# A change to a kernel

A Trainium2 kernel in Tile for eight cores. Each change is traced through the code before it is run; then its result is given, and at the end why.

## The inputs

From the reference program:

~~~python
kernel_name = 'mk_macaron_d2_jaxref_r4_6ea76e'
~~~

The reference program's inputs, by name, type and shape, before any split over the cores:

~~~text
L0_attn_x: bfloat16 [8, 1024, 256]
L0_attn_w_qkv: bfloat16 [256, 768]
L0_attn_w_out: bfloat16 [256, 256]
L0_attn_b_out: bfloat16 [256]
L0_ffn_Wr: bfloat16 [256, 8]
L0_ffn_br: bfloat16 [8]
L0_ffn_W_up: bfloat16 [4, 256, 682]
L0_ffn_b_up: bfloat16 [4, 682]
L0_ffn_W_down: bfloat16 [8, 682, 256]
L0_ffn_b_down: bfloat16 [8, 256]
L1_attn_ln_gamma: bfloat16 [256]
L1_attn_ln_beta: bfloat16 [256]
L1_attn_in_proj_w: bfloat16 [1024, 256]
L1_attn_conv_w: bfloat16 [512, 1, 4]
L1_attn_conv_b: bfloat16 [512]
L1_attn_x_proj_w: bfloat16 [96, 512]
L1_attn_dt_proj_w: bfloat16 [512, 64]
L1_attn_dt_proj_b: bfloat16 [512]
L1_attn_A_log: bfloat16 [512, 16]
L1_attn_D: bfloat16 [512]
L1_attn_out_proj_w: bfloat16 [256, 512]
L1_ffn_W_r: bfloat16 [256, 256]
L1_ffn_W_k: bfloat16 [256, 256]
L1_ffn_W_v: bfloat16 [256, 256]
L1_ffn_mu_r: bfloat16 [256]
L1_ffn_mu_k: bfloat16 [256]
~~~

## The kernel

This version passes the check below. Parts that the changes do not touch are left out, as marked.

~~~python
import concourse.bass as bass
from concourse import mybir
from concourse.masks import make_identity
from concourse.kernels.custom_comms.mesh import tile_mesh_allgather_device, tile_mesh_alltoall_device
F = mybir.dt.float32
B = mybir.dt.bfloat16
ALU = mybir.AluOpType
ACT = mybir.ActivationFunctionType
AX = mybir.AxisListType
GROUPS = [list(range(8))]
NT, D, E, FF = 8, 256, 8, 682
BIG = 3.0e38
LIMIT = 3600.0
FT, BT = 52.0, 24.0
KF = [128, 128, 128, 128, 128, 42]
def input_shard_spec():
    return {"L0_attn_x": (("core_a", "core_b", "hbm"), None, None)}
def run(gen):
    for _ in gen:
        pass
class Stream:
    def __init__(self, gen, total):
        self.gen, self.total, self.t, self.done = gen, total, 0.0, False
    def step(self):
        try:
            self.t += next(self.gen)
        except StopIteration:
            self.done = True
def weave(*streams, until=None):
    while True:
        live = [s for s in streams if not s.done]
        if not live or (until is not None and until.done):
            return
        min(live, key=lambda s: s.t / s.total).step()
class K:
    def __init__(self, tc, ins, outs, pools):
        self.tc, self.nc, self.ins, self.outs = tc, tc.nc, ins, outs
        self.cp, self.wp, self.ps, self.dp = pools
    def const(self, shape, dt, name):
        return self.cp.tile(shape, dt, name=name, tag=name)
    def work(self, shape, dt, tag, bufs=2):
        return self.wp.tile(shape, dt, name=tag, tag=tag, bufs=bufs)
    def pconst(self, shape, dt, name):
        return self.pp.tile(shape, dt, name=name, tag=name, bufs=1)
    def pwork(self, shape, dt, tag, bufs=2):
        return self.pp.tile(shape, dt, name=tag, tag=tag, bufs=bufs)
    def mm(self, shape=(128, 512), dt=F, tag="mm"):
        return self.ps.tile(list(shape), dt, name=tag, tag=tag, bufs=2)
    def ring(self, pool, *tags, bufs=1):
        n = [0]
        def alloc(shape=(128, 512), dt=F):
            n[0] += 1
            t = tags[n[0] % len(tags)]
            return pool.tile(list(shape), dt, name=t, tag=t, bufs=bufs)
        return alloc
# ... lines 56 to 68 left out
        self.ident = c([128, 128], B, "ident")
        make_identity(nc, self.ident[:])
        self.ones = c([128, 128], B, "ones")
# ... lines 72 to 103 left out
    def setup_late(self):
# ... lines 105 to 113 left out
        self.bo = pc([1, 2, D], B, "bo")
        nc.sync.dma_start(self.bo[:], ins["L0_attn_b_out"][:].unsqueeze(0).unsqueeze(0).to_broadcast([1, 2, D]))
        self.wnat = {}
        for nm, key, nb in (("L1_ffn_W_r", "wr", 2), ("L1_ffn_W_k", "wk", 2), ("L1_ffn_W_v", "wv", 2), ("L1_attn_in_proj_w", "win", 8)):
# ... lines 118 to 134 left out
        nc.gpsimd.memset(self.mask[:], BIG)
        nc.gpsimd.affine_select(self.mask[:], self.mask[:], pattern=[[1, 128]], compare_op=ALU.is_ge, fill=0.0, base=0, channel_multiplier=-1)
        self.mask2 = pc([128, 128], F, "cmask2")
        nc.gpsimd.memset(self.mask2[:], BIG)
        nc.gpsimd.affine_select(self.mask2[:], self.mask2[:], pattern=[[-1, 128]], compare_op=ALU.is_ge, fill=-BIG, base=0, channel_multiplier=1)
        self.nsel = pc([128, 4, 16], B, "nsel")
        nc.gpsimd.memset(self.nsel[:], 0.0)
# ... lines 142 to 144 left out
    def make_grid(self):
        nc = self.nc
        self.grid = self.const([128, 6, 15], F, "grid")
        g0 = self.grid[:, 0, :]
        nc.gpsimd.iota(g0, [[1, 15]], base=1, channel_multiplier=0, allow_small_or_imprecise_dtypes=True)
        for r in range(5, -1, -1):
            nc.vector.tensor_scalar(self.grid[:, r, :], g0, 16.0 ** -(r + 1), None, ALU.mult)
    def make_vec(self):
        nc = self.nc
        p = self.mm((128, 128), B)
        nc.tensor.transpose(p[:, 0:24], self.stage[0:24, :], self.ident[0:24, 0:24])
        self.bup = self.const([128, 24], F, "bup")
        nc.vector.tensor_copy(self.bup[:], p[:, 0:24])
    def make_vec_late(self):
        nc = self.nc
        p = self.mm((128, 128), B)
        nc.tensor.transpose(p[:, 0:44], self.stage2[0:44, :], self.ident[0:44, 0:44])
        self.vec = self.const([128, 44], F, "vec")
        nc.vector.tensor_copy(self.vec[:], p[:, 0:44])
    def v(self, nm, i):
        r = self.vrow[nm] + i
        return self.vec[:, r:r + 1]
    def setup_attn(self):
        nc, c = self.nc, self.pconst
        self.wq = c([128, 2, 16, 32], B, "wq")
        self.wk = c([128, 2, 16, 32], B, "wk")
        for w, o, s in ((self.wq, 0, 0.25), (self.wk, 256, 1.0)):
            nc.gpsimd.memset(w[:], 0.0)
            for k in range(2):
                nc.vector.tensor_scalar(w[:, k, :, 0:16], self.wqkv[:, k, o:o + 256].rearrange("p (h i) -> p h i", i=16), s, None, ALU.mult)
        self.V = c([128, NT, 16, 17], B, "V")
        nc.gpsimd.memset(self.V[:, :, :, 16:17], 1.0)
        self.kq = {}
    def tpose(self, dst, srcs, scale=None, eng="v"):
        nc = self.nc
        p = self.mm((128, 512), B)
        off, n = 0, srcs[0].shape[1]
        for s in srcs:
            m = s.shape[0]
            nc.tensor.transpose(p[0:n, off:off + m], s, self.ident[0:m, 0:m])
            off += m
        if scale is None:
            nc.vector.tensor_copy(dst, p[0:n, 0:off])
        else:
            for d_, sc in zip(dst, scale):
                nc.vector.tensor_scalar(d_, p[0:n, 0:off], sc, None, ALU.mult)
    def setup_l1(self):
        nc, c = self.nc, self.const
        om = c([128, 4], F, "om")
        r = self.vrow["L1_ffn_mu_r"]
        nc.vector.tensor_scalar(om[:], self.vec[:, r:r + 4], -1.0, 1.0, ALU.mult, ALU.add)
        self.rk = {}
        for key, o in (("wr", 0), ("wk", 2)):
            cur, prv = c([128, 2, D], B, key + "T"), c([128, 2, D], B, key + "Tp")
            for k in range(2):
                self.tpose((cur[:, k, :], prv[:, k, :]), [self.wnat[key][:, b, 128 * k:128 * k + 128] for b in range(2)],
                           scale=(self.vec[:, r + o + k:r + o + k + 1], om[:, o + k:o + k + 1]))
                yield 1.0
            self.rk[key] = (cur, prv)
        self.wvT = c([128, 2, D], B, "wvT")
        for k in range(2):
            self.tpose((self.wvT[:, k, :],), [self.wnat["wv"][:, b, 128 * k:128 * k + 128] for b in range(2)], scale=(0.25,))
            yield 0.6
        cw = c([128, 4, 4], F, "cw")
        nc.vector.tensor_copy(cw[:], self.convw[:])
        self.WcT = []
        for tap in range(4):
            t = c([128, 2, 512], B, f"WcT{tap}")
            sc = self.pwork([128, 4, D], B, "convs", 1)
            for b in range(4):
                nc.gpsimd.tensor_scalar(sc[:, b, :], self.wnat["win"][:, b, :], cw[:, b, tap:tap + 1], 1.0, ALU.mult, ALU.mult)
            yield 0.5
            for k in range(2):
                self.tpose(t[:, k, :], [sc[:, b, 128 * k:128 * k + 128] for b in range(4)])
                yield 0.6
            self.WcT.append(t)
        self.WzT = c([128, 2, 512], B, "WzT")
        for k in range(2):
            self.tpose(self.WzT[:, k, :], [self.wnat["win"][:, 4 + b, 128 * k:128 * k + 128] for b in range(4)])
            yield 0.6
        self.xpT = c([128, 4, 96], B, "xpT")
        for b in range(4):
            self.tpose(self.xpT[:, b, :], [self.wnat["xp"][:, 128 * b:128 * b + 128]])
            yield 0.6
# ... lines 229 to 236 left out
        nc.scalar.activation(self.A[:], self.alog[:], ACT.Exp)
        nc.vector.tensor_scalar(self.A[:], self.A[:], -1.0, None, ALU.mult)
        self.diagD = []
        for b in range(4):
            t = c([128, 128], B, f"diagD{b}")
            nc.vector.tensor_scalar(t[:], self.ident[:], self.v("L1_attn_D", b), None, ALU.mult)
            self.diagD.append(t)
    def stats(self, x, eps=1e-5):
        nc, n = self.nc, x.shape[1]
        mv = self.work([128, 4, 2], F, "mv", 6)
        sts = []
        for i in range(n):
            st = self.work([128, 6], F, "bnst", 4)
            nc.vector.bn_stats(st[:], x[:, i, :])
            sts.append(st)
        for i in range(n):
            nc.vector.bn_aggr(mv[:, i, :], sts[i][:])
        return mv, self.rsqrt(mv[:, 0:n, 1], eps)
    def rsqrt(self, var, eps):
        nc, n = self.nc, var.shape[1]
        ve = self.work([128, 4], F, "ve", 6)
        nc.gpsimd.tensor_scalar(ve[:, 0:n], var, 1.0, eps, ALU.mult, ALU.add)
        rs = self.work([128, 4], F, "rs", 6)
        nc.gpsimd.tensor_tensor(rs[:, 0:n], ve[:, 0:n], self.mhalf[:, 0:n], ALU.pow)
        return rs
    def normT(self, x, dst, ps, evac="v", lag=1.0):
        nc, n = self.nc, x.shape[1]
        mv, rs = self.stats(x)
        yield lag
        xn = self.work([128, 4, D], B, "xn", 3)
        for i in range(n):
            nc.vector.tensor_scalar(xn[:, i, :], x[:, i, :], mv[:, i, 0:1], rs[:, i:i + 1], ALU.subtract, ALU.mult)
        yield 1.0
        yield from self.tposeN(xn, dst, n, ps, evac)
    def tposeN(self, xn, dst, n, ps, evac="v"):
        nc = self.nc
        per = 2 if n <= 2 else 1
        for q in range(0, 2, per):
            p = ps((128, per, 128 * n), B)
            for k in range(per):
                for i in range(n):
                    nc.tensor.transpose(p[:, k, 128 * i:128 * i + 128], xn[:, i, 128 * (q + k):128 * (q + k) + 128], self.ident[:])
            if evac[q % len(evac)] == "a":
                nc.scalar.activation(dst[:, q:q + per, :], p[:], ACT.Copy)
            else:
                nc.vector.tensor_copy(dst[:, q:q + per, :], p[:])
            yield 1.0
    def scores(self, x, S, t0, xnT, ps, evac="av"):
# ... lines 285 to 290 left out
        lg = self.work([128, n, E], F, "slog")
        nc.vector.tensor_tensor(lg[:], p[:], self.br[:].unsqueeze(1).to_broadcast([128, n, E]), ALU.add)
        yield 1.0
        m = self.work([128, n], F, "smax")
# ... lines 295 to 302 left out
        rc = self.work([128, n], F, "srec")
# ... lines 304 to 306 left out
    def up(self, xnT, c, g, f, mid, ps):
# ... lines 308 to 313 left out
        else:
            t = self.mid5[g] if f == 5 else self.mp.tile([128, 512], B, name=f"mid{g}{f}", tag=f"mid{g}{f}", bufs=1)
# ... lines 316 to 319 left out
    def down_psum(self, t, g, mid, ps):
        nc = self.nc
        c, i = divmod(t, 4)
        p = ps()
        for f in range(6):
            nc.tensor.matmul(p[:], mid[c, g, f][:, 128 * i:128 * i + 128], self.Wd[:, 2 * g:2 * g + 2, f, :], start=(f == 0), stop=(f == 5))
            if f == 2:
                yield 0.8
        self.pd = p
    def Ytile(self):
        return self.pwork([128, E, D], B, "Yexp", self.ybufs)
    def down_store(self, Y, t, g, mid, ps, eng="a"):
        nc = self.nc
        yield from self.down_psum(t, g, mid, ps)
        p = self.pd
        dst = Y[:, 2 * g:2 * g + 2, :].rearrange("p e d -> p (e d)")
        if eng == "a":
            nc.scalar.activation(dst, p[:], ACT.Copy)
        else:
            nc.vector.tensor_copy(dst, p[:])
    def moe_early(self, xnT, mid, Y, ts, pu, pd):
        for g in range(5):
            for f in range(6):
                if g < 4:
                    self.up(xnT, 0, g, f, mid, pu)
                    yield 0.6
                if g > 0 and f % 2 == 1 and f // 2 < len(ts):
                    yield from self.down_store(Y[ts[f // 2]], ts[f // 2], g - 1, mid, pd)
                    yield 0.8
    def moe_up1(self, xnT, mid, pu):
        for g in range(4):
            for f in range(6):
                self.up(xnT, 1, g, f, mid, pu)
                yield 0.6
    def combine(self, t, Y, G, x, xo, ps, gated=False, engs="vvavpvap"):
        nc = self.nc
        if not gated:
            dg = self.work([128, E, 128], B, "dg", 2)
            for e in range(E):
                g = G[:, t, e:e + 1]
                if engs[e] == "p":
                    nc.gpsimd.tensor_scalar(dg[:, e, :], self.ident[:], g, 1.0, ALU.mult, ALU.mult)
                elif engs[e] == "a":
                    nc.scalar.activation(dg[:, e, :], self.ident[:], ACT.Copy, scale=g)
                else:
                    nc.vector.tensor_scalar(dg[:, e, :], self.ident[:], g, None, ALU.mult)
            yield 1.0
        p = ps((128, 256))
        for e in range(E):
            nc.tensor.matmul(p[:], self.ident[:] if gated else dg[:, e, :], Y[:, e, :], start=(e == 0), stop=(e == E - 1))
        yield 1.0
        nc.vector.tensor_tensor(xo, x, p[:], ALU.add)
    def down_gate(self, t, mid, G, x, xo, ps):
        nc = self.nc
        for g in range(4):
            yield from self.down_psum(t, g, mid, ps)
            p = self.pd
            for e in range(2):
                nc.vector.scalar_tensor_tensor(xo, p[:, 256 * e:256 * e + 256], G[:, t, 2 * g + e:2 * g + e + 1],
                                               x if g + e == 0 else xo, ALU.mult, ALU.add)
            yield 0.8
    def down_gated(self, Y, t, mid, G, ps):
        nc = self.nc
        for g in range(4):
            yield from self.down_psum(t, g, mid, ps)
            p = self.pd
            for e in range(2):
                nc.scalar.activation(Y[:, 2 * g + e, :], p[:, 256 * e:256 * e + 256], ACT.Copy, scale=G[:, t, 2 * g + e:2 * g + e + 1])
            yield 0.8
    def route(self, S, ps, out):
        nc, tc = self.nc, self.tc
        mine = self.work([128, E, NT], F, "a2a_in", 2)
        nc.vector.tensor_copy(mine[:], S[:].rearrange("p t e -> p e t"))
        sc = self.work([128, 8, NT], F, "a2a_out", 2)
        tile_mesh_alltoall_device(tc, sc[:], mine[:], replica_groups=GROUPS)
        s = sc[:].rearrange("p r t -> p (r t)")
        lo = self.work([128, 1], F, "lo", 2)
        nc.vector.memset(lo[:], 0.0)
        yield 2.6
        for r in range(6):
            cmp = self.work([128, 15, 64], B, "cmp", 1)
            nc.vector.scalar_tensor_tensor(cmp[:], s.unsqueeze(1).to_broadcast([128, 15, 64]), lo[:, 0:1],
                                           self.grid[:, r, :].unsqueeze(2).to_broadcast([128, 15, 64]), ALU.subtract, ALU.is_ge)
            cnt = self.work([128, 15], B, "cnt", 2)
            with nc.allow_low_precision("counts up to 64 are exact in bf16"):
                nc.vector.tensor_reduce(cnt[:], cmp[:], AX.X, ALU.add)
            yield 2.4
            p = ps((128, 15))
            nc.tensor.matmul(p[:], self.ones[:], cnt[:], start=True, stop=True)
            ge = self.work([128, 15], F, "ge", 2)
            j = self.work([128, 1], F, "jj", 2)
            nc.vector.tensor_scalar(ge[:], p[:], 1023.5, None, ALU.is_ge, ALU.add, accum_out=j[:])
            lo2 = self.work([128, 1], F, "lo", 2)
            nc.vector.scalar_tensor_tensor(lo2[:], j[:], 16.0 ** -(r + 1), lo[:], ALU.mult, ALU.add)
            lo = lo2
            yield 0.9
        thr = self.work([128, 8, 1], F, "thr", 2)
        tile_mesh_allgather_device(tc, thr[:], lo[:], "R p f -> S p R f", replica_groups=GROUPS)
        yield 1.2
        m = self.work([128, NT, E], F, "gmask", 2)
        nc.vector.tensor_tensor(m[:], S[:], thr[:].rearrange("p e o -> p (o e)").unsqueeze(1).to_broadcast([128, NT, E]), ALU.is_ge)
        G = self.work([128, NT, E], F, "G", 2)
        nc.vector.scalar_tensor_tensor(G[:], m[:], 0.5, S[:], ALU.mult, ALU.mult)
        out.append(G)
        yield 0.3
    def qkv(self, x, b, ps):
        nc = self.nc
        xnT = self.pwork([128, 2, 256], B, "xnT", 2)
        yield from self.normT(x, xnT[:], ps, "v")
        sq = []
        for g in range(4):
            p = ps((128, 2, 256))
            for a, w in enumerate((self.wq, self.wk)):
                for k in range(2):
                    nc.tensor.matmul(p[:, a, :], w[:, k, 4 * g:4 * g + 4, :], xnT[:, k, :], start=(k == 0), stop=(k == 1))
            t = self.pconst([128, 2, 256], B, f"kq{g}{b}")
            nc.vector.tensor_copy(t[:], p[:])
            self.kq[g, b] = t
            sq.append(self.pwork([128, 512], B, "qksq", 4))
            nc.gpsimd.tensor_tensor(sq[g][:], t[:].rearrange("p a l -> p (a l)"), t[:].rearrange("p a l -> p (a l)"), ALU.mult)
            yield 0.6
        p = ps((128, 2, 256))
        for i in range(2):
            for k in range(2):
                nc.tensor.matmul(p[:, i, :], xnT[:, k, 128 * i:128 * i + 128], self.wqkv[:, k, 512:768], start=(k == 0), stop=(k == 1))
        nc.vector.tensor_copy(self.V[:, 2 * b:2 * b + 2, :, 0:16], p[:].rearrange("p t (h i) -> p t h i", i=16))
        yield 0.6
        p = ps()
        for g in range(4):
            nc.tensor.matmul(p[0:16, :], self.nsel[:, g, :], sq[g][:], start=(g == 0), stop=(g == 3))
        nc.vector.tensor_reduce(self.norm[:, b, :], p[0:16, :].rearrange("p (a l) -> p a l", a=2), AX.X, ALU.max)
        yield 0.6
    def check_range(self, ps):
        nc = self.nc
        m = self.work([16, 2], F, "nmax", 1)
        nc.vector.tensor_reduce(m[:], self.norm[:].rearrange("p b a -> p a b"), AX.X, ALU.max)
        pr = self.work([16, 1], F, "nprod", 1)
        nc.vector.tensor_tensor(pr[:], m[:, 0:1], m[:, 1:2], ALU.mult)
        ok = self.work([16, 1], B, "nok", 1)
        nc.vector.tensor_scalar(ok[:], pr[:], LIMIT, None, ALU.is_le)
        p = ps((1, 1))
        nc.tensor.matmul(p[:], self.ones[0:16, 0:1], ok[:], start=True, stop=True)
        self.flag = self.work([1, 1], mybir.dt.int32, "nflag", 1)
        nc.vector.tensor_scalar(self.flag[:], p[:], 15.5, None, ALU.is_lt)
    def exact_attention(self, x, b, pss, psm, pst):
        nc = self.nc
        nc.sync.dma_start(x, self.backup[b][:])
        ob = self.ob[b] = self.pwork([128, 2, 16, 16], B, "ob", 2)
        for h in range(16):
            g, j = divmod(h, 4)
            r = slice(32 * j, 32 * j + 32)
            for qi in range(2):
                nk = 2 * b + qi + 1
                n = 128 * nk
                s = pss((128, 1024))
                for kt in range(nk):
                    nc.tensor.matmul(s[:, 128 * kt:128 * kt + 128], self.kq[g, b][r, 0, 128 * qi:128 * qi + 128],
                                     self.kq[g, kt // 2][r, 1, 128 * (kt % 2):128 * (kt % 2) + 128], start=True, stop=True)
                sf = self.pwork([128, 1024], F, "Yexp", self.ybufs)
                if nk > 1:
                    nc.vector.tensor_copy(sf[:, 0:n - 128], s[:, 0:n - 128])
                nc.vector.tensor_tensor(sf[:, n - 128:n], s[:, n - 128:n], self.mask2[:], ALU.min)
                nm = self.work([128, 1], F, "xmax", 2)
                nc.vector.tensor_reduce(nm[:], sf[:, 0:n], AX.X, ALU.max)
                nn = self.work([128, 1], F, "xneg", 2)
                nc.vector.tensor_scalar(nn[:], nm[:], -1.0, None, ALU.mult)
                pr = self.pwork([128, 1024], B, "prob", 4)
                den = self.work([128, 1], F, "xden", 2)
                nc.scalar.activation(pr[:, 0:n], sf[:, 0:n], ACT.Exp, bias=nn[:], accum_out=den[:])
                pt = psm((128, 1024), B)
                for kt in range(nk):
                    nc.tensor.transpose(pt[:, 128 * kt:128 * kt + 128], pr[:, 128 * kt:128 * kt + 128], self.ident[:])
                pT = self.pwork([128, 1024], B, "prob", 4)
                nc.vector.tensor_copy(pT[:, 0:n], pt[:, 0:n])
                o = pst((128, 16))
                for kt in range(nk):
                    nc.tensor.matmul(o[:], pT[:, 128 * kt:128 * kt + 128], self.V[:, kt, h, 0:16], start=(kt == 0), stop=(kt == nk - 1))
                rd = self.work([128, 1], F, "xrec", 2)
                nc.vector.reciprocal(rd[:], den[:])
                nc.vector.tensor_scalar(ob[:, qi, h, :], o[:], rd[:], None, ALU.mult)
    def attention(self, b, pss, pso):
        nc = self.nc
        nk = 2 * b + 2
        units = [(g, kp, hp) for g in range(4) for kp in range(b + 1) for hp in range(2)]
        st, o = {}, {}
        ob = self.ob[b] = self.pwork([128, 2, 16, 16], B, "ob", 2)
        def qk(u):
            g, kp, hp = u
            s = pss((128, 2, 2, 256))
            for kk in range(2):
                q0 = 128 * kk if kp == b else 0
                for jj in range(2):
                    j = 2 * hp + jj
                    nc.tensor.matmul(s[:, jj, kk, q0:256], self.kq[g, kp][32 * j:32 * j + 32, 1, 128 * kk:128 * kk + 128],
                                     self.kq[g, b][32 * j:32 * j + 32, 0, q0:256], start=True, stop=True)
            st[u] = s
        def pv(u):
            g, kp, hp = u
            if kp == 0 and hp == 0:
                if g % 2 == 0:
                    o["t"] = pso((128, 2, 2, 4, 17))
                o[g] = o["t"][:, g % 2]
            pr = st.pop(u)
            for kk in range(2):
                kt = 2 * kp + kk
                for jj in range(2):
                    j = 2 * hp + jj
                    for qi in range(kk if kp == b else 0, 2):
                        nc.tensor.matmul(o[g][:, qi, j, :], pr[:, jj, kk, 128 * qi:128 * qi + 128], self.V[:, kt, 4 * g + j, :],
                                         start=(kt == 0 and j == 0 and qi == 0 and g % 2 == 0), stop=(kt == nk - 1 and j == 3 and qi == 1 and g % 2 == 1))
            if kp == b and hp == 1 and g % 2 == 1:
                rc = self.pwork([128, 2, 2, 4], F, "rcp", 2)
                nc.vector.reciprocal(rc[:], o["t"][:, :, :, :, 16])
                for gg in range(2):
                    h = 4 * (g - 1 + gg)
                    nc.vector.tensor_tensor(ob[:, :, h:h + 4, :], o["t"][:, gg, :, :, 0:16], rc[:, gg].unsqueeze(3).to_broadcast([128, 2, 4, 16]), ALU.mult)
        qk(units[0])
        for n, u in enumerate(units):
            if n + 1 < len(units):
                qk(units[n + 1])
            g, kp, hp = u
            s = st[u]
            pr = self.pwork([128, 2, 2, 256], B, "prob", 4)
            if kp < b:
                nc.scalar.activation(pr[:], s[:], ACT.Exp)
            else:
                for kk in range(2):
                    nc.scalar.activation(pr[:, :, kk, 128 * kk:256], s[:, :, kk, 128 * kk:256], ACT.Exp)
                for kk in range(2):
                    d = pr[:, :, kk, 128 * kk:128 * kk + 128]
                    nc.vector.tensor_tensor(d, d, self.mask[:].unsqueeze(1).to_broadcast([128, 2, 128]), ALU.min)
            st[u] = pr
            if n > 0:
                pv(units[n - 1])
            yield 0.9 if kp < b else 0.75
        pv(units[-1])
    def out_proj(self, x, b, psm):
        nc = self.nc
        obT = self.pwork([128, 2, 256], B, "obT", 2)
        yield from self.tposeN(self.ob[b][:].rearrange("p t h i -> p t (h i)"), obT[:], 2, psm, "v")
        p = psm((128, 2, 256))
        nc.tensor.matmul(p[:], self.ones[0:1, :], self.bo[:], start=True, stop=False)
        for i in range(2):
            for k in range(2):
                nc.tensor.matmul(p[:, i, :], obT[:, k, 128 * i:128 * i + 128], self.wo[:, k, :], start=False, stop=(i == 1 and k == 1))
        yield 1.0
        nc.vector.tensor_tensor(x, x, p[:], ALU.add)
        yield 1.0
    def rwkv(self, x, out, c, xT, ps, lag=1.0):
        nc = self.nc
        o, L = 256 * c, 256
        yield from self.normT(x, xT[:, :, 1 + o:1 + o + L], ps, "a", lag=lag)
        (kc, kp), (rc, rp) = self.rk["wk"], self.rk["wr"]
        p = ps((128, 2, 256))
        for b in range(2):
            for k in range(2):
                nc.tensor.matmul(p[:, b, :], kc[:, k, 128 * b:128 * b + 128], xT[:, k, 1 + o:1 + o + L], start=(k == 0), stop=False)
                nc.tensor.matmul(p[:, b, :], kp[:, k, 128 * b:128 * b + 128], xT[:, k, o:o + L], start=False, stop=(k == 1))
        yield 1.2
        rl = self.pwork([128, 2, 256], B, "krelu", 1)
# ... lines 580 to 583 left out
        for i in range(2):
            q = o + 128 * i
            for k in range(2):
                nc.tensor.matmul(p[:, i, :], xT[:, k, 1 + q:1 + q + 128], rc[:, k, :], start=(k == 0), stop=False)
                nc.tensor.matmul(p[:, i, :], xT[:, k, q:q + 128], rp[:, k, :], start=False, stop=(k == 1))
        yield 1.5
        th = self.pwork([128, 2, 256], B, "rth", 1)
# ... lines 591 to 596 left out
        m = self.pwork([128, 2, 256], F, "rm", 1)
        nc.vector.scalar_tensor_tensor(m[:], th[:], 1.0, p[:], ALU.add, ALU.mult)
        nc.gpsimd.tensor_tensor(out, x, m[:], ALU.add)
        yield 2.0
    def prep(self, x, c, hT, ps, s, lag=1.5, pool=False):
# ... lines 602 to 610 left out
        nc.gpsimd.tensor_tensor(rr, rs[:, 0:2], rs2[:, 0:2], ALU.mult)
        nc.gpsimd.tensor_scalar(c1, rs[:, 0:2], 1.0, 1.0, ALU.mult, ALU.add)
        nc.gpsimd.tensor_tensor(c0, mv[:, 0:2, 0], rs[:, 0:2], ALU.mult)
        nc.gpsimd.tensor_scalar(c0, c0, -1.0, 0.0, ALU.mult, ALU.add)
        yield 2.0 * lag - 1.0
        hn = self.work([128, 4, D], B, "xn", 3)
# ... lines 617 to 619 left out
        for i in range(2):
            nc.gpsimd.tensor_scalar(x[:, i, :], x[:, i, :], c1[:, i:i + 1], c0[:, i:i + 1], ALU.mult, ALU.add)
        p = ps((128, 2, 256), B)
        for k in range(2):
            for i in range(2):
                nc.tensor.transpose(p[:, k, 128 * i:128 * i + 128], hn[:, i, 128 * k:128 * k + 128], self.ident[:])
        yield 1.0
        for k in range(2):
# ... lines 628 to 667 left out
        cd = self.dp.tile([16, 256], B, name="cdram", tag="cdram", bufs=2)
# ... lines 669 to 698 left out
    def scan_state(self, s):
        nc = self.nc
        L = 256
# ... lines 702 to 704 left out
        def diag(q):
            t = self.pwork([128, 2, 128, 4], B, "dB", 3)
            for i in range(2):
                nc.vector.tensor_tensor(t[:, i], self.identr[:], s["bt"][:, i, 4 * q:4 * q + 4].unsqueeze(1).to_broadcast([128, 128, 4]), ALU.mult)
            dBs[q] = t
        def drive(n, q):
            p = self.pq.tile([128, 2, 256], F, name="pb", tag="pb", bufs=3)
            for bb in range(2):
                b = 2 * q + bb
                for i in range(2):
                    nc.tensor.matmul(p[:, bb, 128 * i:128 * i + 128], s["uT"][:, i, 128 * b:128 * b + 128], dBs[n // 4][:, i, :, n % 4], start=True, stop=True)
                pbs[n, b] = p[:, bb, :]
        def decay(k):
            n, b = steps[k]
            a = self.pwork([128, 256], F, "dA", 10)
            nc.scalar.activation(a[:], s["delta"][:, b, :], ACT.Exp, scale=self.A[:, b, n:n + 1])
            dAs[n, b] = a
        def accum(n):
            if n == 0:
                s["y"] = [self.pq.tile([128, 2, 256], F, name=f"y{q}", tag=f"y{q}", bufs=1) for q in range(2)]
                for b in range(4):
                    nc.tensor.matmul(s["y"][b // 2][:, b % 2, :], self.diagD[b][:], s["uc"][:, b, :], start=(b % 2 == 0), stop=False)
            for q in range(2):
                nc.tensor.matmul(s["y"][q][:].rearrange("p a l -> p (a l)"), self.ident[:], hs[n][:, 2 * q:2 * q + 2, :].rearrange("p a l -> p (a l)"), start=False, stop=(n == 15))
        def close(n, keep):
            if keep:
                nc.gpsimd.tensor_copy(s["last"][:, n, :], hs[n][:, :, L - 1])
            nc.gpsimd.tensor_tensor(hs[n][:], hs[n][:], s["crep"][n // 4][:, n % 4, :].unsqueeze(1).to_broadcast([128, 4, L]), ALU.mult)
        def step(k, prev):
            n, b = steps[k]
            if b == 0:
                hs[n] = self.pwork([128, 4, 256], B, "h", 4)
            nc.vector.tensor_tensor_scan(hs[n][:, b, :], dAs[n, b][:], pbs[n, b], 0.0 if prev is None else prev[:, n, b:b + 1], ALU.mult, ALU.add)
        return dict(diag=diag, drive=drive, decay=decay, accum=accum, close=close, step=step)
    def scan(self, ss, c):
        AHEAD = 8
# ... lines 741 to 749 left out
        for k in range(64):
# ... lines 751 to 760 left out
            if b % 2 == 0:
                if b == 2 and n > 1:
                    e["accum"](n - 2)
                if n < 15:
                    e["drive"](n + 1, b // 2)
                elif more:
                    nx["drive"](0, b // 2)
            e["step"](k, prev)
            if b == 0 and n > 0:
                e["close"](n - 1, more)
            if c and k == 1:
                ss[c - 1]["em"]["close"](15, True)
            if c and k == 4:
                ss[c - 1]["em"]["accum"](14)
                ss[c - 1]["em"]["accum"](15)
            if c and k == 7:
                self.gate(ss[c - 1])
            yield 0.75
        if not more:
            e["close"](15, False)
            e["accum"](14)
            e["accum"](15)
    def gate(self, s):
        nc = self.nc
        s["y3"] = self.pwork([128, 4, 256], B, "z", 1)
        for q in range(2):
            nc.vector.tensor_tensor(s["y3"][:, 2 * q:2 * q + 2, :], s["sz"][:, 2 * q:2 * q + 2, :], s["y"][q][:], ALU.mult)
    def finish(self, s, x, ps):
        nc = self.nc
        p = ps((128, 2, 256))
        for i in range(2):
            for b in range(4):
                nc.tensor.matmul(p[:, i, :], s["y3"][:, b, 128 * i:128 * i + 128], self.woT[:, b, :], start=(b == 0), stop=(b == 3))
        yield 1.0
        nc.vector.tensor_tensor(x, x, p[:], ALU.add)
        yield 1.0
    def send(self, fin, t0, nt):
        nc = self.nc
        ev = self.pwork([128, 8, 2 * D], B, "every", 1)
        tile_mesh_allgather_device(self.tc, ev[:], fin[:].rearrange("p t d -> p (t d)"), "R p f -> S p R f", replica_groups=GROUPS)
        yield 1.0
        for i in range(nt):
            o = 128 * (t0 + i)
            nc.sync.dma_start(self.outs[0][:, o:o + 128, :].rearrange("r p d -> p r d"), ev[:, :, D * i:D * i + D])
ORDERED = {mybir.EngineType.Activation, mybir.EngineType.PE, mybir.EngineType.DVE, mybir.EngineType.Pool}
def kernel(tc, ins, outs):
    nc = tc.nc
    with tc.sbuf_pool(name="const", bufs=1) as cp, tc.sbuf_pool(name="work", bufs=2) as wp, \
            tc.psum_pool(name="ps", bufs=2) as ps, tc.tile_pool(name="dram", bufs=2, space=bass.MemoryType.DRAM) as dp, \
# ... lines 810 to 812 left out
        X = [cp.tile([128, 2, D], F, name=f"X{t}", tag=f"X{t}")[:] for t in range(4)]
        with tc.sbuf_pool(name="ph1", bufs=1) as k.pp, tc.psum_pool(name="psA", bufs=2) as pacc:
            accs = k.ring(pacc, "acc0", "acc1")
            acc, oacc, tl = accs, k.ring(pacc, "acc0"), k.ring(pacc, "acc1")
            psu = tc.psum_pool(name="psU", bufs=1, reuse_waits="tile")
            uring = k.ring(psu.__enter__(), "u0", "u1", "u2", "u3")
            k.ybufs = 2
            k.setup()
            S = k.work([128, NT, E], F, "S", 2)
            xm = [k.work([128, 2, 512], B, "xm", 2)[:] for c in range(2)]
            weave(Stream(k.scores(k.xin[0][:], S, 0, xm[0], k.mm), 1), Stream(k.scores(k.xin[1][:], S, 4, xm[1], acc), 1))
            k.make_grid()
            k.make_vec()
            mid, G = {}, []
            Y = {t: k.Ytile() for t in range(2)}
            k.setup_late()
            route = Stream(k.route(S, k.mm, G), 1)
            route.step()
            k.setup_attn()
            k.mid1 = {(g, f): k.pconst([128, 512], B, f"mid1{g}{f}") for g in range(4) for f in range(6)}
            for g in range(4):
                nc.gpsimd.memset(k.mid1[g, 5][:], 0.0)
                nc.gpsimd.memset(k.mid1[g, 5][32:64, :], 1.0)
            def bulk():
                yield from k.moe_early(xm[0], mid, Y, range(2), uring, acc)
                yield from k.moe_up1(xm[1], mid, uring)
            bulk = Stream(bulk(), 1)
            weave(route, bulk, until=route)
            G = G[0]
            def xi(t):
                return k.xin[t // 4][:, t % 4, :]
            def xo(t):
                return X[t // 2][:, t % 2, :]
            S2 = k.work([128, NT, E], F, "S", 2)
            xm2 = []
            k.ob = {}
            k.norm = k.const([16, 4, 2], F, "qknorm")
            k.backup = {}
            def tail(b, ps, evac="v", first=True):
                if first:
                    k.backup[b] = dp.tile([128, 2, D], F, name=f"backup{b}", tag=f"backup{b}", bufs=1)
                    nc.sync.dma_start(k.backup[b][:], X[b])
                yield from k.out_proj(X[b], b, ps)
                if b % 2 == 0 and first:
                    xm2.append(k.work([128, 2, 512], B, "xm", 2)[:])
                yield from k.scores(X[b], S2, 2 * b, xm2[b // 2][:, :, 256 * (b % 2):256 * (b % 2) + 256], ps, evac)
            def gates(ts):
                for t in ts:
                    yield from k.down_gate(t, mid, G, xi(t), xo(t), k.mm)
            def start():
                for t in range(2):
                    yield from k.combine(t, Y[t], G, xi(t), xo(t), acc, engs="vvvpvvvp")
                yield from k.qkv(X[0], 0, acc)
            bulk.t, bulk.total = 0.0, 14.0
            weave(bulk, Stream(start(), 12.0))
            psu.__exit__(None, None, None)
            pss = tc.psum_pool(name="psS", bufs=2, reuse_waits="tile")
            pq = pss.__enter__()
            s2 = k.ring(pq, "s2", bufs=2)
            def ahead(b):
                if b < 3:
                    yield from gates((2 * b + 2, 2 * b + 3))
                    yield from k.qkv(X[b + 1], b + 1, k.mm)
                else:
                    k.make_vec_late()
                    yield from k.setup_l1()
            for b in range(4):
                side = [Stream(ahead(b), 19.0 if b < 3 else 20.0)]
                if b > 0:
                    side.append(Stream(tail(b - 1, tl), 9.0))
                weave(Stream(k.attention(b, s2, oacc), 6.0 + 7.2 * b), *side)
            k.check_range(k.mm)
            run(tail(3, tl, "a"))
            with tc.If(nc.values_load(k.flag[:], min_val=0, max_val=1) != 0):
                for b in range(4):
                    k.exact_attention(X[b], b, s2, k.mm, oacc)
                    run(tail(b, tl, first=False))
            pss.__exit__(None, None, None)
        with tc.sbuf_pool(name="ph2", bufs=1) as k.pp, tc.psum_pool(name="psB", bufs=1, reuse_waits="tile") as k.pq:
            m2, yr, pbr = k.ring(k.pq, "m2"), k.ring(k.pq, "y0", "y1"), k.ring(k.pq, "pb", bufs=3)
            mid, G = {}, []
            k.mid1, k.ybufs = None, 4
            Y = {t: k.Ytile() for t in range(2)}
            route = Stream(k.route(S2, yr, G), 1)
            early = Stream(k.moe_early(xm2[0], mid, Y, range(2), k.mm, pbr), 1)
            route.step()
            xT1 = k.pconst([128, 2, 1 + 1024], B, "xT1")
            hT = k.pconst([128, 2, 3 + 1024], B, "hT")
            nc.gpsimd.memset(xT1[:, :, 0:1], 0.0)
            nc.gpsimd.memset(hT[:, :, 0:3], 0.0)
            weave(route, early)
            G = G[0]
            chunks = [dict() for _ in range(4)]
            def front(c, ps, engs):
                for t in (2 * c, 2 * c + 1):
                    yield from k.combine(t, Y[t], G, xo(t), xo(t), ps, gated=t > 1, engs=engs)
                yield from k.rwkv(X[c], X[c], c, xT1, ps, lag=1.5 if c == 0 else 3.5)
                yield from k.prep(X[c], c, hT, ps, chunks[c], lag=1.5 if c == 0 else 3.0, pool=c > 0)
            def back(c):
                if c < 3:
                    yield 5.0
                fin = k.pwork([128, 2, D], B, "fin", 1)
                pr = m2
                yield from k.finish(chunks[c], X[c], pr)
                yield from k.rwkv(X[c], fin[:], c, xT1, pr, lag=3.5 if c < 3 else 1.5)
                yield from k.send(fin, 2 * c, 2)
            def downs(ts, ps):
                for t in ts:
                    Y[t] = k.Ytile()
                    yield from k.down_gated(Y[t], t, mid, G, ps)
            def rest():
                yield from downs((2, 3), yr)
                yield from k.moe_up1(xm2[1], mid, k.mm)
            weave(Stream(front(0, pbr, "vvpavvpa"), 39.3), Stream(rest(), 27.0))
            k.identr = k.pconst([128, 128, 4], B, "identr")
            nc.gpsimd.tensor_copy(k.identr[:], k.ident[:].unsqueeze(2).to_broadcast([128, 128, 4]))
            chunks[0]["em"] = k.scan_state(chunks[0])
            for c in range(4):
                main = Stream(k.scan(chunks, c), 64 * 0.75)
                side = []
                if c < 3:
                    side.append(Stream(front(c + 1, k.mm, "vpavpvap"), FT))
                def other(c=c):
                    if c > 0:
                        yield from back(c - 1)
                    if c < 2:
                        yield from downs((2 * c + 4, 2 * c + 5), m2)
                side.append(Stream(other(), (14.0, 35.0, 26.0, 26.0)[c]))
                weave(main, *side)
            k.gate(chunks[3])
            run(back(3))
~~~

## The check

Each version is built for the chip and then run in the instruction-level simulator with its race detector on. The run must end, and the outputs must be finite and agree with the reference within bounds. A version can fail by a data race, a semaphore race, a deadlock, NaN or inf, wrong values, a read of memory that it has not written, or a refusal by the build. The simulator fills memory that was never written with NaN and refuses most reads of bytes that still belong to an earlier tile. Tile gives a tile its slot at its first write; tiles of one tag take their slots in the order in which the code first writes them, while other ready work may be reordered; a deadlock over slots is found when the kernel is built.

## Change 1, to the kernel above

~~~diff
--- before.py
+++ after.py
@@ -172,7 +172,8 @@
             nc.gpsimd.memset(w[:], 0.0)
             for k in range(2):
                 nc.vector.tensor_scalar(w[:, k, :, 0:16], self.wqkv[:, k, o:o + 256].rearrange("p (h i) -> p h i", i=16), s, None, ALU.mult)
-        self.V = c([128, NT, 16, 17], B, "V")
+        self.V = c([128, NT, 16, 32], B, "V")
+        nc.gpsimd.memset(self.V[:, :, :, 16:32], 0.0)
         nc.gpsimd.memset(self.V[:, :, :, 16:17], 1.0)
         self.kq = {}
     def tpose(self, dst, srcs, scale=None, eng="v"):
@@ -210,7 +211,7 @@
         self.WcT = []
         for tap in range(4):
             t = c([128, 2, 512], B, f"WcT{tap}")
-            sc = self.pwork([128, 4, D], B, "convs", 1)
+            sc = self.pwork([128, 4, D], B, "Yexp", self.ybufs)
             for b in range(4):
                 nc.gpsimd.tensor_scalar(sc[:, b, :], self.wnat["win"][:, b, :], cw[:, b, tap:tap + 1], 1.0, ALU.mult, ALU.mult)
             yield 0.5
@@ -400,19 +401,19 @@
             cmp = self.work([128, 15, 64], B, "cmp", 1)
             nc.vector.scalar_tensor_tensor(cmp[:], s.unsqueeze(1).to_broadcast([128, 15, 64]), lo[:, 0:1],
                                            self.grid[:, r, :].unsqueeze(2).to_broadcast([128, 15, 64]), ALU.subtract, ALU.is_ge)
-            cnt = self.work([128, 15], B, "cnt", 2)
-            with nc.allow_low_precision("counts up to 64 are exact in bf16"):
-                nc.vector.tensor_reduce(cnt[:], cmp[:], AX.X, ALU.add)
-            yield 2.4
-            p = ps((128, 15))
-            nc.tensor.matmul(p[:], self.ones[:], cnt[:], start=True, stop=True)
+            yield 1.4
+            p = ps((128, 15, 8))
+            for q in range(8):
+                nc.tensor.matmul(p[:], self.ones[:], cmp[:, :, 8 * q:8 * q + 8], start=(q == 0), stop=(q == 7))
+            cnt = self.work([128, 15], F, "cnt", 2)
+            nc.vector.tensor_reduce(cnt[:], p[:], AX.X, ALU.add)
             ge = self.work([128, 15], F, "ge", 2)
             j = self.work([128, 1], F, "jj", 2)
-            nc.vector.tensor_scalar(ge[:], p[:], 1023.5, None, ALU.is_ge, ALU.add, accum_out=j[:])
+            nc.vector.tensor_scalar(ge[:], cnt[:], 1023.5, None, ALU.is_ge, ALU.add, accum_out=j[:])
             lo2 = self.work([128, 1], F, "lo", 2)
             nc.vector.scalar_tensor_tensor(lo2[:], j[:], 16.0 ** -(r + 1), lo[:], ALU.mult, ALU.add)
             lo = lo2
-            yield 0.9
+            yield 1.2
         thr = self.work([128, 8, 1], F, "thr", 2)
         tile_mesh_allgather_device(tc, thr[:], lo[:], "R p f -> S p R f", replica_groups=GROUPS)
         yield 1.2
@@ -435,7 +436,7 @@
             t = self.pconst([128, 2, 256], B, f"kq{g}{b}")
             nc.vector.tensor_copy(t[:], p[:])
             self.kq[g, b] = t
-            sq.append(self.pwork([128, 512], B, "qksq", 4))
+            sq.append(self.pwork([128, 512], B, "qksq", 2))
             nc.gpsimd.tensor_tensor(sq[g][:], t[:].rearrange("p a l -> p (a l)"), t[:].rearrange("p a l -> p (a l)"), ALU.mult)
             yield 0.6
         p = ps((128, 2, 256))
@@ -497,14 +498,13 @@
                 rd = self.work([128, 1], F, "xrec", 2)
                 nc.vector.reciprocal(rd[:], den[:])
                 nc.vector.tensor_scalar(ob[:, qi, h, :], o[:], rd[:], None, ALU.mult)
-    def attention(self, b, pss, pso):
-        nc = self.nc
-        nk = 2 * b + 2
-        units = [(g, kp, hp) for g in range(4) for kp in range(b + 1) for hp in range(2)]
+    def attention(self, b, pss, pso, psm):
+        nc = self.nc
+        pairs = [(g, kp) for g in range(4) for kp in range(b + 1)]
         st, o = {}, {}
         ob = self.ob[b] = self.pwork([128, 2, 16, 16], B, "ob", 2)
-        def qk(u):
-            g, kp, hp = u
+        def qk(u, hp):
+            g, kp = u
             s = pss((128, 2, 2, 256))
             for kk in range(2):
                 q0 = 128 * kk if kp == b else 0
@@ -512,35 +512,11 @@
                     j = 2 * hp + jj
                     nc.tensor.matmul(s[:, jj, kk, q0:256], self.kq[g, kp][32 * j:32 * j + 32, 1, 128 * kk:128 * kk + 128],
                                      self.kq[g, b][32 * j:32 * j + 32, 0, q0:256], start=True, stop=True)
-            st[u] = s
-        def pv(u):
-            g, kp, hp = u
-            if kp == 0 and hp == 0:
-                if g % 2 == 0:
-                    o["t"] = pso((128, 2, 2, 4, 17))
-                o[g] = o["t"][:, g % 2]
-            pr = st.pop(u)
-            for kk in range(2):
-                kt = 2 * kp + kk
-                for jj in range(2):
-                    j = 2 * hp + jj
-                    for qi in range(kk if kp == b else 0, 2):
-                        nc.tensor.matmul(o[g][:, qi, j, :], pr[:, jj, kk, 128 * qi:128 * qi + 128], self.V[:, kt, 4 * g + j, :],
-                                         start=(kt == 0 and j == 0 and qi == 0 and g % 2 == 0), stop=(kt == nk - 1 and j == 3 and qi == 1 and g % 2 == 1))
-            if kp == b and hp == 1 and g % 2 == 1:
-                rc = self.pwork([128, 2, 2, 4], F, "rcp", 2)
-                nc.vector.reciprocal(rc[:], o["t"][:, :, :, :, 16])
-                for gg in range(2):
-                    h = 4 * (g - 1 + gg)
-                    nc.vector.tensor_tensor(ob[:, :, h:h + 4, :], o["t"][:, gg, :, :, 0:16], rc[:, gg].unsqueeze(3).to_broadcast([128, 2, 4, 16]), ALU.mult)
-        qk(units[0])
-        for n, u in enumerate(units):
-            if n + 1 < len(units):
-                qk(units[n + 1])
-            g, kp, hp = u
-            s = st[u]
+            st[u, hp] = s
+        def expo(u, hp):
+            s = st[u, hp]
             pr = self.pwork([128, 2, 2, 256], B, "prob", 4)
-            if kp < b:
+            if u[1] < b:
                 nc.scalar.activation(pr[:], s[:], ACT.Exp)
             else:
                 for kk in range(2):
@@ -548,11 +524,51 @@
                 for kk in range(2):
                     d = pr[:, :, kk, 128 * kk:128 * kk + 128]
                     nc.vector.tensor_tensor(d, d, self.mask[:].unsqueeze(1).to_broadcast([128, 2, 128]), ALU.min)
-            st[u] = pr
+            st[u, hp] = pr
+        def pv(u):
+            g, kp = u
+            if kp == 0:
+                o[g] = pso((128, 256))
+            for kk in range(2):
+                q0 = 128 * kk if kp == b else 0
+                for j in range(4):
+                    nc.tensor.matmul(o[g][32 * j:32 * j + 32, q0:256], self.V[:, 2 * kp + kk, 4 * g + j, :], st[u, j // 2][:, j % 2, kk, q0:256],
+                                     start=(kp == 0 and kk == 0), stop=(kp == b and kk == 1))
+            if kp == b:
+                of = self.pwork([128, 256], B, "oT", 1)
+                nc.vector.tensor_copy(of[:], o[g][:])
+                o[g] = of
+        def norm(g):
+            p = psm((128, 2, 128), B)
+            for qi in range(2):
+                nc.tensor.transpose(p[:, qi, :], o[g][:, 128 * qi:128 * qi + 128], self.ident[:])
+            t = p[:].rearrange("p t (j i) -> p t j i", j=4)
+            rc = self.pwork([128, 2, 4], F, "rcp", 2)
+            nc.vector.reciprocal(rc[:], t[:, :, :, 16])
+            nc.vector.tensor_tensor(ob[:, :, 4 * g:4 * g + 4, :], t[:, :, :, 0:16], rc[:].unsqueeze(3).to_broadcast([128, 2, 4, 16]), ALU.mult)
+        qk(pairs[0], 0)
+        qk(pairs[0], 1)
+        late = None
+        for n, u in enumerate(pairs):
+            w = 0.9 if u[1] < b else 0.75
+            expo(u, 0)
+            if n + 1 < len(pairs):
+                qk(pairs[n + 1], 0)
+            yield w
+            expo(u, 1)
+            if n + 1 < len(pairs):
+                qk(pairs[n + 1], 1)
             if n > 0:
-                pv(units[n - 1])
-            yield 0.9 if kp < b else 0.75
-        pv(units[-1])
+                pv(pairs[n - 1])
+                if late is not None:
+                    norm(late)
+                late = pairs[n - 1][0] if pairs[n - 1][1] == b else None
+            yield w
+        pv(pairs[-1])
+        if late is not None:
+            norm(late)
+        yield 0.5
+        norm(3)
     def out_proj(self, x, b, psm):
         nc = self.nc
         obT = self.pwork([128, 2, 256], B, "obT", 2)
@@ -880,10 +896,11 @@
                 side = [Stream(ahead(b), 19.0 if b < 3 else 20.0)]
                 if b > 0:
                     side.append(Stream(tail(b - 1, tl), 9.0))
-                weave(Stream(k.attention(b, s2, oacc), 6.0 + 7.2 * b), *side)
+                weave(Stream(k.attention(b, s2, oacc, k.mm if b == 3 else tl), 6.0 + 7.2 * b), *side)
             k.check_range(k.mm)
+            unsafe = nc.values_load(k.flag[:], min_val=0, max_val=1)
             run(tail(3, tl, "a"))
-            with tc.If(nc.values_load(k.flag[:], min_val=0, max_val=1) != 0):
+            with tc.If(unsafe != 0):
                 for b in range(4):
                     k.exact_attention(X[b], b, s2, k.mm, oacc)
                     run(tail(b, tl, first=False))
~~~

### Trace

**1. The hunks in order.**
- setup_attn: `V` goes from [128,8,16,17] to [128,8,16,32] bf16, with a Pool memset of columns 16:32 before the memset of column 16.
- setup_l1: `sc` moves from tag `convs` (1 slot) to tag `Yexp` (`ybufs` = 2 in phase 1).
- route: eight accumulating matmuls on `cmp` into a [128,15,8] PSUM tile, then a DVE reduce into an fp32 `cnt`; the yields change.
- qkv: `qksq` goes from 4 slots to 2.
- attention: pairs instead of units, a transposed output, new tag `oT` (1 slot), a new `norm` that takes `psm`.
- kernel: `psm` is `tl` for b < 3 and `k.mm` for b = 3; `values_load` moves ahead of `tail(3, ...)`.

**2. V.** Who writes columns 17 to 31? The memset of 16:32 does; the memset of 16:17 follows on the same bytes, an overlap Tile tracks. qkv writes 0:16. `exact_attention` reads `self.V[:, kt, h, 0:16]`. All 32 columns are defined.

**3. Space.** V grows by 8·16·15·2 = 3840 B, oT adds 512, convs frees 2048, qksq frees 2·1024 = 2048, rcp frees about 64, cnt gains about 60. The growth is a few hundred bytes; the total cannot be formed.

**4. sc under Yexp.** A Yexp slot holds 8·256·2 = 4096 B; sc needs 2048. Y[0] and Y[1] are last read by the ungated `combine` in `start()`, before b = 3. Taps 0 and 1 take the two slots; tap 2 waits for the transposes of tap 0, which come before it. Nothing circular.

**5. Route.** For q = 0 the moving operand is cmp[:,:,0:8], N = 120, for q = 7 it is 56:64. The output is 480 B, in one bank, with start at q = 0 only. Summing eight columns gives the same count over 64 entries and 128 partitions, at most 8192, exact in fp32. `cnt` is now fp32, so the removed low-precision permission has nothing left to cover. The yield stands before `p = ps(...)`, so no PSUM tile is held across it.

**6. Does the shorter route disturb the shared `acc` ring?** Route now lasts 2.6 + 6·2.6 + 1.5 = 19.7. Bulk then stands at 20.0, inside g = 3, and moe_early continues beside `start()`. Walking the weave with totals 14 and 12: combine takes a tile at .083, down takes one at .086, combine adds at .167, down evacuates at .143. The next combine tile comes at .25 to .286 with no down tile held; down takes the other at .286 and evacuates at .343; the last is taken at .4 and evacuated at .457, before qkv's transposes at .5. At most two tiles are held, on different tags.

**7. qksq with two slots.** Can sq[2] ever be written? It waits for the release of sq[0], that is, for the `nsel` matmul with g = 0, which the code writes later. That matmul needs sq[0] and a PSUM slot. The slot needs the kq copies of g = 2, 3; neither reads sq[2]. So nsel 0 runs, frees sq[0], then sq[2] is written; nsel 1 frees sq[1] for sq[3]. Inside qkv there is no cycle.

**8. The same with other streams between.** If engines keep code order (the use of `ORDERED` is left out), a Pool operation queued behind sq[2] must not feed PE work ahead of nsel. In `start()` the neighbour is moe_up1; parts of `up` are left out, but its PSUM evacuation cannot be on Pool, as the Trainium skill's PSUM page says. At b = 0 the neighbour is attention, which uses no Pool. At b = 1 and 2, ahead spends 12.8 on gates and 3 on normT; g = 2 is issued at 17.0/19 = .895 and nsel at 18.8/19 = .989. The tail's rsqrt on Pool is at 3/9 = .333 and its matmuls near .667, before the window. The softmax end of `scores` is partly left out; `srec` appears to fall near .889. No printed line closes a cycle.

**9. Score and probability slots.** qk(n+1,0) needs the PSUM slot freed by expo(n,0), which precedes it. With four `prob` slots, pair n−1 and pair n hold two each; pv(n−1) precedes expo(n+1,0). Holds for the first pair, a middle one and the last.

**10. pv.** Out is partitions 32j:32j+32, columns q0:256 of a [128,256] fp32 tile, 1024 B. The stationary operand is [128,32], the moving one [128,256−q0]. Does start for j = 1 clear j = 0's bits? The PSUM page of the Trainium skill says `first_mm` clears bank × written quadrants, and each j is its own quadrant. At b = 0: kk = 0 starts all 256 columns, kk = 1 adds 128:256. At b = 3: start at kp = 0, kk = 0, last at kp = 3, kk = 1. The masked half of pr is neither written nor read: expo writes `128 * kk:256`, pv reads from q0 = 128·kk on the diagonal.

**11. oT with one slot, worst at b = 0.** At n = 2, pv(1) writes of1 before norm(0) reads of0 in code. The copy of1 waits for norm(0)'s transposes on PE; those need only of0 and an acc1 slot. At n = 3, pv(2) waits on copy of1, norm(1)'s transposes wait on norm(0)'s multiply, already ahead on DVE. At the end, copy of3 waits for norm(2), then norm(3) runs. It drains. For b ≥ 1 norm(g) precedes the next copy.

**12. acc1 shared with the tail.** out_proj holds its tile across a yield, then adds on DVE. Could norm fall inside and block that add? The hold is at fractions .111 to .222. For b = 1 norm(0) is at 5.85/13.2 = .443, then .693, .943. For b = 2: 7.8/20.4 = .382, .632, .882. All miss the hold. Scores' matmul is partly left out, yet its printed end shows no yield before `lg`. At b = 3 k.mm is shared with `tpose`, which evacuates without a yield.

**13. norm's operands.** The transposes take bf16 in and out, 128 columns each, aligned pairs. i = 32, column 16 is the denominator and 0:16 the values, giving [128,2,4,16], matching ob. Only one tensor input is in PSUM. Rounding sums to bf16 costs well under one percent, beside an ob that is bf16 already.

**14. values_load.** The flag is written in check_range before it; the value is used by `tc.If` only. No later write to `nflag` exists.

**15. Weighing.** The riskiest new access is the write of sq[2] into a slot that a later nsel matmul frees; it closes because that matmul depends on neither sq[2] nor sq[3], and the windows in step 8 are clear. Next is acc1, closed by the fractions in step 12. The remaining doubt is left-out code and a few hundred bytes of space. The forecast is a pass.

Verdict before the run: it passes the check (chance of passing: 75 in 100).

### Result

The version read memory that it had not written, or went out of bounds.

~~~text
concourse.bass_interp.WorkerFailure: Worker process crashed during simulation: 1 (exit code 1), 2 (exit code 1), 3 (exit code 1), 4 (exit code 1), 5 (exit code 1), 7 (exit code 1), 8 (exit code 1)
Worker 1 raised RuntimeError: Attempt to read data for sbuf tensor Yexp_309 (id: 61) accessed memory that's uninitialized
(The other workers' errors are in this exception's `raised`, and on stderr.)
~~~

## Trying a fix

Worker 1 read unwritten bytes of a `Yexp` tile, almost surely `Y[0]`; 309 and id 61 cannot be derived from the page. Route's new yields total 2.6 + 6·2.6 + 1.5 = 19.7 instead of 23.9, and `until=route` stops bulk at 20.0 instead of 24.0. Experts 6 and 7 of `Y[0]` are stored only on the step from 24.8, of `Y[1]` from 26.4. In `start()`, `combine(0)` writes its matmuls over all eight experts at 1/12 = .083, while bulk needs 4.8/14 = .343 to reach the store. The read therefore precedes the write in code order, and Tile has no dependency to add that makes the read wait. The repair can advance bulk to its former position after route; doing so between the two weaves keeps the new route yields. Phase 2 finishes both streams before combining.

~~~diff
--- before.py
+++ after.py
@@ -855,4 +855,6 @@
             bulk = Stream(bulk(), 1)
             weave(route, bulk, until=route)
+            while bulk.t < 23.9:
+                bulk.step()
             G = G[0]
             def xi(t):
~~~

Bulk enters the second weave at 24.0. It stores `Y[0]` experts 6 and 7 on its step at .057, before combine's matmuls at .083, and those of `Y[1]` at .171, before .25. No tile or space is added, and the order beside `start()` is that of the passing kernel. The remaining risk is a fault in the new attention or `qksq` slots that this stop hid. Chance of passing: 85 in 100.

The patched version passed the check.

The run confirms that writing bulk's steps up to 24.0 before `start()` cures the fault in the simulator; the patched version was not run on a chip. It gives up interleaving those steps with `start()`. The stores of g = 4 still precede their reads only by yield costs, so 23.9 and the totals 14.0 and 12.0 must be recounted when costs change. No run tested the attention and `qksq` hunks alone.

## Why change 1 failed

Tile takes dependencies from the order in which the code writes instructions, so a read that the code writes before its operand's write does not wait for that write. `moe_early` fills experts 6 and 7 only in its round g = 4, and only the yield costs of the streams put that round ahead of `combine`. Before the change, route's 23.9 left only the g = 4 stores of `moe_early`, and then `moe_up1`, to the next weave. A chip would be harmed: the matmuls would add old SBUF bytes to the result.

The trace in hindsight. Step 6 went wrong. It derived the deciding facts correctly: "Bulk then stands at 20.0, inside g = 3, and moe_early continues beside `start()`", with combine taking its tile at .083. It then asked only whether the `acc` ring could run out of PSUM slots, and did not check that `Y[t]` was complete when `combine` ran.

The step's own list has the last two evacuations at .343 and .457. They are the stores of experts 6 and 7, while the matmuls over `range(E)` are traced at .083 and .25. Setting `Y[:, e, :]` beside `dst = Y[:, 2 * g:2 * g + 2, :]` would have shown the read before the write.

Step 15 therefore ranked `qksq` and acc1 as the risks and never named Y. Step 4 looked at Y only as an earlier owner of the `Yexp` slots.

To carry over. When a change alters the yield costs or the total of a woven stream, work out where the other streams now stand, above all where they stop if it is the `until` of the weave. Check that each part of a tile that a stream reads is written by code traced earlier. A step that frees PSUM slots in time does not show that its SBUF result came in time.
